# A change to a kernel

A Trainium2 kernel in raw Bass. Each change is traced through the code before it is run; then its result is given, and at the end why.

## The inputs

The reference program's inputs, by name, type and shape:

~~~text
x: float32 [4, 256, 512]
ctx_4096: float32 [4, 1601, 512]
L0_xattn_Wq: float32 [512, 512]
L0_xattn_Wk: float32 [512, 128]
L0_xattn_Wv: float32 [512, 128]
L0_xattn_Wo: float32 [512, 512]
L0_ffn_gate_w: float32 [16, 512]
L0_ffn_u: float32 [896, 512]
L0_ffn_g: float32 [896, 512]
L0_ffn_d: float32 [512, 896]
~~~

## The kernel

This version passes the check below. Parts that the changes do not touch are left out, as marked.

~~~python
from contextlib import ExitStack
import concourse.bass as bass
from concourse import mybir
F32 = mybir.dt.float32
F32R = mybir.dt.float32r
U32 = mybir.dt.uint32
ACT = mybir.ActivationFunctionType
ALU = mybir.AluOpType
AX = mybir.AxisListType
P = 128
B, S, D = 4, 256, 512
SK = 1601
C = D // P
HEADS, KV, HD = 32, 8, 16
REP = HEADS // KV
QC = REP * S
TILES = (SK + P - 1) // P
LAST = SK - (TILES - 1) * P
GROUPS = B * KV
NQ = QC // P
PIECES = 4
PIECE = 402
STARTS = [min(i * (PIECE - 2), SK - PIECE) for i in range(PIECES)]
UNITS = NQ * PIECES
PAIRS = UNITS // 2
FOUR = 4
E, INTER = 16, 56
F = E * INTER
# ... lines 29 to 32 left out
KROWS = 3 * HD
SROWS = KROWS + 2
HALF = QC // 2
ROWS = 64
KB = 1024
# ... lines 38 to 43 left out
AT_EARLY_END = AT_WORK + 23 * KB
AT_RES = AT_WORK + 17 * KB
AT_XN = AT_RES + 16 * KB
AT_WT = AT_XN + 32 * KB
# ... lines 48 to 57 left out
def k_base(nc):
    return (nc.sbuf_base + 63) // 64 * 64
def product(pe, out, lhsT, rhs, chunks, first=True, last=True, between=None):
    steps = [(p, q, c) for p, q in PARTS for c in chunks]
    for i, (p, q, c) in enumerate(steps):
        mm = pe.matmul(out, lhsT(p, c), rhs(q, c), start=first and i == 0,
# ... lines 64 to 67 left out
def project(nc, k):
    base = [k_base(nc) + AT_EARLY_END]
    def sb(name, shape, dt):
# ... lines 71 to 73 left out
        t = nc.alloc_sbuf_tensor_at(name, shape, dt, offset=base[0])
        base[0] += (size + 63) // 64 * 64
        return t
    def sem(name):
        return k.sem(name)
    wraw = sb("wraw", [P, C, D + 2 * P], F32)
    w = [sb(f"w{n}", [P, C, D + 2 * P], F32R) for n in ("hi", "lo")]
    tok = [sb(f"tok{i}", [P, 4, D], F32) for i in range(2)]
    tokT = [[k.at(f"tokT{n}{i}", [P, C, 4 * P], AT_TURNED + 8 * KB * (2 * i + j), F32R)
             for j, n in enumerate(("hi", "lo"))] for i in range(2)]
    out = [[sb(f"out{n}{i}", [P, 4 * P], F32R) for n in ("hi", "lo")] for i in range(2)]
    vT = k.at("vT", [P, 4 * P], AT_WO - 2 * KB)
# ... lines 86 to 89 left out
    assert base[0] - k_base(nc) <= AT_EXPAND
    band = [k.at(f"band{i}", [2 * E, F], AT_TURNED + 32 * KB + 4 * KB * i) for i in range(2)]
# ... lines 92 to 112 left out
    stored = [sem(f"stored{i}") for i in range(2)]
# ... lines 114 to 119 left out
    QU = 8
    X_TILES = B * S // P
# ... lines 122 to 134 left out
    def product_no(b, r):
        return 0 if is_first(b, r) else QU + 4 * b + r
    def x_tile(u, j):
        return 4 * (u + 1) + j
    def q_no(u, m):
        return 1 + 4 * u + m
    def sync(sp):
        def load_x(u):
            if u == 1:
                sp.wait_ge(turned, 4)
            sp.dma_start(tok[1 - u][:], x_tok[512 * u:512 * u + 512, :].rearrange("(t p) d -> p t d", p=P)
                         ).then_inc(tok_loaded[1 - u], 16)
        def load(b, r):
            if isinstance(b, int) and b == 0 and r < 2:
                if r == 1:
                    sp.wait_ge(turned, x_tile(1, 0))
            elif r < 2:
                sp.wait_ge(turned, first_tile(b - 1, r + 2) + tiles(r + 2))
            else:
                sp.wait_ge(turned, X_TILES + TILES * b + 4 * (r - 1))
            src = k.ctx[bass.ds(b, 1), 512 * r:512 * r + P * (tiles(r) - 1) + rows(r), :]
            sp.dma_start(tok[r % 2][0:rows(r), 0:tiles(r), :],
                         src.rearrange("o (t p) d -> p (o t) d", p=rows(r))).then_inc(tok_loaded[r % 2], 16)
# ... lines 158 to 174 stand in the diff
        load_weights(0, k.wv, D + P, D + 2 * P)
        load_weights(1, k.wk, D, D + P)
        load_x(0)
        load_weights(2, k.wq, 0, D)
        load_x(1)
        store_k(0, 0)
        load(0, 1)
        store_q(0)
        load(0, 2)
        store_q(1)
        load(0, 3)
        def batch(b):
            for r in range(4):
                load(b, r)
                if r < 3:
                    store_k(b - 1, r + 1)
            store_k(b, 0)
# ... lines 192 to 198 stand in the diff
        for raw, w_dram in ((k.g_raw, k.g), (k.u_raw, k.u)):
            sp.dma_start(raw[:], w_dram.rearrange("(m p) d -> p m d", p=P)).then_inc(k.gu_loaded, 16)
        for r in range(1, 4):
            store_k(B - 1, r)
    def gpsimd(pool):
        nc.gpsimd.memset(k.ident[:], 0.0).then_inc(id_zero, 1)
        pool.wait_ge(id_zero, 1)
        nc.gpsimd.affine_select(out=k.ident[:], in_=k.ident[:], compare_op=ALU.not_equal, fill=1.0, base=0,
                                pattern=[[-1, P]], channel_multiplier=1).then_inc(id_ready, 1)
        for i, (lo, hi) in enumerate(((D + P, D + 2 * P), (D, D + P), (0, D))):
            pool.wait_ge(w_loaded[i], 16)
            nc.gpsimd.tensor_copy(w[0][:, :, lo:hi], wraw[:, :, lo:hi]).then_inc(w_hi_done, 1)
            pool.wait_ge(w_hi_done, i + 1)
            nc.gpsimd.tensor_tensor(w[1][:, :, lo:hi], wraw[:, :, lo:hi], w[0][:, :, lo:hi].bitcast(F32),
                                    ALU.subtract).then_inc(w_ready, 1)
        pool.wait_ge(w_ready, 3)
        for i in range(2):
            k.fix_rows(pool, i)
        nc.gpsimd.memset(k.expand[:].bitcast(F32), 0.0).then_inc(consts, 1)
        nc.gpsimd.iota(k.expert_no[:], [[1, E]], base=0, channel_multiplier=0,
                       allow_small_or_imprecise_dtypes=True).then_inc(consts, 1)
# ... lines 220 to 222 left out
        for i in range(2):
            nc.gpsimd.affine_select(out=band[i][:], in_=band[i][:], compare_op=ALU.is_ge, fill=0.0,
                                    base=INTER * E * i, pattern=[[1, F]], channel_multiplier=-INTER
                                    ).then_inc(consts, 1)
            pool.wait_ge(consts, 5 + 2 * i)
            nc.gpsimd.affine_select(out=band[i][:], in_=band[i][:], compare_op=ALU.is_ge, fill=0.0,
                                    base=INTER - 1 - INTER * E * i, pattern=[[-1, F]], channel_multiplier=INTER
# ... lines 230 to 232 left out
    def tensor(pe):
        early = iter(range(UNITS))
        def row():
# ... lines 236 to 274 left out
        def unit(b, r, then, between=None):
# ... lines 276 to 280 left out
            product(pe, vt_bank[:, 0:cols], lambda p, c: w[p][:, c, D + P:D + 2 * P],
# ... lines 282 to 288 left out
            product(pe, kq_bank[r % 2][:, 0:cols], lambda p, c: w[p][:, c, D:D + P],
# ... lines 290 to 305 left out
        with pe.Fori(1, B - 1) as b:
            for r in range(4):
                unit(b, r, following(b, r))
        for r in range(4):
            unit(B - 1, r, following(B - 1, r) if r < 3 else None, row)
        for _ in range(UNITS):
            row()
    def scalar(act):
        act.sem_inc(v_free, 1)
        def turn_part(slot, j, t, np_, bank):
            act.wait_ge(turned, t + 1)
            src = turn_bank[bank].rearrange("p (c n) -> p c n", c=C)[:, :, 0:np_]
            nc.scalar.activation(tokT[slot][0][:, :, P * j:P * j + np_], src, ACT.Copy).then_inc(turn_hi, 1)
        def turn_x(u, some):
            if u == 1:
                act.wait_ge(kq_ready, 1)
            for j in some:
                turn_part(1 - u, j, x_tile(u, j), P, x_tile(u, j) % 3)
        def turn_ctx(b, r, some):
            if isinstance(b, int) and (b, r) == (0, 1):
                act.wait_ge(kq_ready, q_no(1, 0))
            elif some[0] == 0 and not is_first(b, r):
                act.wait_ge(kq_ready, QU + 4 * b + r - 1)
            for j in some[:tiles(r)]:
                turn_part(r % 2, j, first_tile(b, r) + j, rows(r), bank_no(r, j))
        def q_of(u, turn_next):
            for m in range(C):
# ... lines 333 to 339 stand in the diff
        def unit(b, r, then):
            if then:
                turn_ctx(*then, FIRST_TILES)
            n, np_ = tiles(r), rows(r)
            cols = P * (n - 1) + np_
            act.wait_ge(vt_ready, 4 * b + r + 1)
            nc.scalar.activation(vT[:, 0:cols], vt_bank[:, 0:cols], ACT.Copy).then_inc(vt_copied, 1)
            if is_first(b, r):
                turn_x(0, FIRST_TILES)
            if then and then[1] < 3:
# ... lines 350 to 356 stand in the diff
            act.wait_ge(v_ready, 4 * b + r + 1)
            dst = k.v[0:np_, bass.ds(2 * b, 2), 4 * r:4 * r + n, :].rearrange("p h t d -> p t h d")
            src = v_bank[0:np_, 0:P * n].rearrange("p (t h d) -> p t h d", t=n, h=2)
            nc.scalar.activation(dst, src, ACT.Copy).then_inc(v_free, 1)
        def std_of(u):
            act.wait_ge(var_ready, 4 * (u + 1))
            nc.scalar.activation(std[:, 4 * u:4 * u + 4], mean_var[:, 4 * u:4 * u + 4, 1], ACT.Sqrt,
                                 bias=k.eps[:]).then_inc(std_ready, 1)
        act.wait_ge(eps_ready, 1)
        turn_ctx(0, 0, range(4))
        std_of(0)
        unit(0, 0, None)
        std_of(1)
        q_of(0, lambda some: turn_x(1, some))
        q_of(1, lambda some: turn_ctx(0, 1, some))
        for r in range(1, 4):
            unit(0, r, following(0, r))
        with act.Fori(1, B - 1) as b:
            for r in range(4):
                unit(b, r, following(b, r))
        for r in range(4):
            unit(B - 1, r, following(B - 1, r) if r < 3 else None)
    def vector(dve):
        dve.sem_inc(k.rows_free, 3)
        def turn_part(slot, j, t, np_, bank):
            dve.wait_ge(turn_hi, t + 1)
            src = turn_bank[bank].rearrange("p (c n) -> p c n", c=C)[:, :, 0:np_]
            hi, lo = (tokT[slot][p][:, :, P * j:P * j + np_] for p in range(2))
            nc.vector.tensor_tensor(lo, src, hi.bitcast(F32), ALU.subtract).then_inc(turn_lo, 1)
        early = iter(range(UNITS))
        def row():
# ... lines 388 to 426 left out
                                        rstd[:, 4 * u + j:4 * u + j + 1], ALU.subtract, ALU.mult
                                        ).then_inc(ln_done, 1)
        def turn_x(u, some):
            for j in some:
                turn_part(1 - u, j, x_tile(u, j), P, x_tile(u, j) % 3)
        turn_ctx(0, 0, range(4))
        normalise(0)
        turn_x(0, FIRST_TILES)
        unit(0, 0, None)
        turn_x(0, LAST_TILE)
        normalise(1)
        q_of(0, lambda some: turn_x(1, some))
        q_of(1, lambda some: turn_ctx(0, 1, some))
        for r in range(1, 4):
            unit(0, r, following(0, r))
        with dve.Fori(1, B - 1) as b:
            for r in range(4):
                unit(b, r, following(b, r))
        for r in range(4):
            unit(B - 1, r, following(B - 1, r) if r < 3 else None, row)
# ... lines 447 to 453 stand in the diff
    def sb(name, shape, dt):
        size = 4
        for n in shape[1:]:
            size *= n
        t = nc.alloc_sbuf_tensor_at(name, shape, dt, offset=base[0])
        base[0] += (size + 63) // 64 * 64
        return t
    def sem(name):
        return k.sem(name)
    ks, qs = [None] * FOUR, [None] * FOUR
    def operands(i):
        ks[i] = sb(f"ks{i}", [P, SK], F32R)
        qs[i] = sb(f"qs{i}", [P, HALF], F32R)
    operands(0)
    piece_max = [sb(f"piece_max{i}", [P, UNITS], F32) for i in range(2)]
    neg_max = [sb(f"neg_max{i}", [P, NQ], F32) for i in range(2)]
    max_hi = [sb(f"max_hi{i}", [NQ, P], F32R) for i in range(2)]
    max_lo = [sb(f"max_lo{i}", [NQ, P], F32R) for i in range(2)]
    operands(1)
    assert base[0] - k_base(nc) <= AT_EARLY_END
    operands(2)
    assert base[0] - k_base(nc) <= AT_XN
    base[0] = k_base(nc) + AT_XN
    operands(3)
    base[0] = k_base(nc) + AT_PROBS
    vg = [sb(f"vg{i}", [P, TILES, 2 * HD], F32) for i in range(2)]
# ... lines 480 to 485 stand in the diff
    tick = sb("tick", [P, 1], F32)
    assert base[0] - k_base(nc) <= AT_GATE
    d_raw = k.at("d_raw", [P, C, F], AT_WO_PARTS)
    gate_raw = k.at("gate_raw", [E, D], AT_GATE_RAW)
    early_bank = [k.bank[:, i, :] for i in (3, 0, 1, 2)]
    score_bank = [k.bank[:, i, :] for i in range(3)]
    pv_bank = k.bank[:, 3, 0:S]
    row_bank = [k.bank[:, 4 + 2 * i:6 + 2 * i, :] for i in range(2)]
    fixed_rows = sem("fixed_rows")
    loaded = [sem(f"qk_loaded{i}") for i in range(FOUR)]
    max_loaded = [sem(f"max_loaded{i}") for i in range(FOUR)]
    rows_ready = sem("rows_ready")
    rows_free = sem("rows_free")
    max_ready = sem("max_ready")
    max_split = sem("max_split")
    scores_ready = sem("scores_ready")
    probs_ready = sem("probs_ready")
    v_ready = sem("vg_ready")
    pv_done = sem("pv_done")
# ... lines 505 to 510 stand in the diff
    att_ready = sem("att_ready")
    att_hi, att_lo = sem("att_hi"), sem("att_lo")
    d_loaded, gate_loaded, wo_loaded = sem("d_loaded"), sem("gate_loaded"), sem("wo_loaded")
    turned = sem("w_turned")
    copied = [sem(f"w_copied{i}") for i in range(2)]
    gate_lo = sem("gate_lo")
# ... lines 517 to 524 stand in the diff
    ONE_BANK = 8 + 8 + 6
    def keys(t):
        return P if t < TILES - 1 else LAST
    def units(part):
        return range(PAIRS * part // TILES, PAIRS * (part + 1) // TILES)
    def row_steps(g, i, t, last):
        ahead, part = divmod(t + AHEAD - TILES, TILES)
        g, i = g + 1 + ahead, i + 1 + ahead
        steps = []
        for u in units(part):
            if u == 3 and not (last and i > FOUR):
                steps.append((g - 1, i - 1, "max"))
            if not (last and i >= FOUR):
                steps.append((g, i, u))
        return steps
    def index(g, step, last=False):
        if step == "max":
            return UNITS + (PAIRS + 1) * g + (3 if not last else 0)
        return UNITS + (PAIRS + 1) * (g - 1) + step + (step >= 3)
    def early_bank_of(step):
        return early_bank[0 if step < ONE_BANK else 1 + (step - ONE_BANK) % 3]
    def first_rows(do):
        for part in range(AHEAD - TILES):
            for u in units(part):
# ... lines 549 to 575 left out
    def stage1_done(engine):
        engine.wait_ge(k.v_done, k.all_v)
        engine.wait_ge(k.v_free, k.all_v + 1)
        engine.wait_ge(k.kq_lo, k.all_kq)
        for i in range(2):
            engine.wait_ge(k.stored[i], k.all_stored)
    def fix_rows(pool, i):
        for low in (32, 96):
            nc.gpsimd.memset(ks[i][low:low + 32, :].bitcast(F32), 1.0).then_inc(fixed_rows, 1)
        pool.wait_ge(fixed_rows, 2 * (i + 1))
    def gpsimd(pool):
        stage1_done(pool)
        pool.wait_ge(k.consts, CONSTS)
        for i in range(2, FOUR):
            fix_rows(pool, i)
        for i in range(2):
            nc.gpsimd.memset(vg[i][:, :, HD:], 1.0).then_inc(fixed_rows, 1)
        for p in range(2):
            nc.gpsimd.memset(k.gateT[p][:, :, E:].bitcast(F32), 0.0).then_inc(fixed_rows, 1)
        def copy(h, i):
            for rows, t0, t1 in ((P, 0, TILES - 1), (LAST, TILES - 1, TILES)):
                src = k.v[0:rows, bass.ds(h + i // FOUR, 1), t0:t1, HD * (i % FOUR):HD * (i % FOUR + 1)]
                nc.gpsimd.tensor_copy(vg[i % 2][0:rows, t0:t1, 0:HD],
                                      src.rearrange("p o t d -> p (o t) d")).then_inc(v_ready, 1)
        def after():
            nc.gpsimd.tensor_tensor(tick[:], k.eps[:], k.eps[:], ALU.add)
# ... lines 602 to 607 stand in the diff
            pool.wait_ge(att_ready, h + 2)
            nc.gpsimd.tensor_copy(here[0], att[:]).then_inc(att_hi, 1)
            pool.wait_ge(att_hi, h + 1)
            after()
            nc.gpsimd.tensor_tensor(here[1], att[:], here[0].bitcast(F32), ALU.subtract).then_inc(att_lo, 1)
        pool.sem_inc(att_ready, 1)
        pool.sem_inc(att_lo, 1)
        copy(0, 0)
        copy(0, 1)
        pool.wait_ge(wo_loaded, 16)
        for i in range(2):
            pool.wait_ge(copied[i], (3 * FC + 1 - i) // 2)
        nc.gpsimd.tensor_copy(k.wo_part[0][:], k.wo_raw[:]).then_inc(wo_hi, 1)
        pool.wait_ge(wo_hi, 1)
        nc.gpsimd.tensor_tensor(k.wo_part[1][:], k.wo_raw[:], k.wo_part[0][:].bitcast(F32), ALU.subtract
                                ).then_inc(wo_lo, 1)
        def copy_next(h, i):
            pool.wait_ge(pv_done, TILES * (FOUR * h + i + 1))
            copy(h, i + 2)
        for i in range(FOUR):
            copy_next(0, i)
        with pool.Fori(1, TURNS - 1) as h:
            for i in range(FOUR):
                copy_next(h, i)
                if i == 2:
                    divide(h - 1)
        for i in range(FOUR - 2):
            copy_next(TURNS - 1, i)
        divide(TURNS - 2)
        divide(TURNS - 1)
    def load(sp, h, i):
# ... lines 639 to 684 stand in the diff
                sp.dma_start(inv[:, c, :], src).then_inc(inv_loaded, 16)
        stage1_done(sp)
        sp.dma_start(d_raw[:], k.d.rearrange("(c p) f -> p c f", p=P)).then_inc(d_loaded, 16)
        sp.dma_start(gate_raw[:], k.gate_w).then_inc(gate_loaded, 16)
        load(sp, 0, 2)
        load(sp, 0, 3)
        sp.dma_start(k.wo_raw[:], k.wo.rearrange("(c p) n -> p c n", p=P)).then_inc(wo_loaded, 16)
        put_max(0, 0)
        def group(h, i, first):
# ... lines 694 to 699 stand in the diff
        for i in range(FOUR):
            group(0, i, True)
        load_sums(0)
        with sp.Fori(1, TURNS - 1) as h:
            for i in range(FOUR):
                group(h, i, False)
            load_sums(h)
# ... lines 707 to 712 stand in the diff
                sp.wait_ge(scores_ready, 2 * TILES * (GROUPS - 1) + 1)
# ... lines 714 to 719 stand in the diff
        if step < ONE_BANK:
            pe.wait_ge(rows_free, step + 3)
        else:
            pe.wait_ge(rows_free, step + 1)
        if step == 0:
            pe.wait_ge(loaded[0], LOADS)
        j, piece, half = piece_of(step)
        rows = slice(ROWS * half, ROWS * half + KROWS)
        pe.matmul(early_bank_of(step)[:, 0:PIECE], qs[0][rows, P * j:P * (j + 1)],
                  ks[0][rows, STARTS[piece]:STARTS[piece] + PIECE], start=True, stop=True).then_inc(rows_ready, 1)
    def rows_step_pe(pe, g, i, step, last=False):
        bank = row_bank[index(i, step, last) % 2]
        if step == "max":
            pe.wait_ge(max_ready, g + 1)
        pe.wait_ge(rows_free, index(g, step, last) + 2)
        if step == "max":
            pe.transpose(bank[0:NQ, 0, 0:P], neg_max[i % 2][:], k.ident[:]).then_inc(rows_ready, 1)
            return
        if step == 0:
            pe.wait_ge(loaded[i % FOUR], LOADS * (g // FOUR + 1) if isinstance(g, int)
                       else LOADS // FOUR * (g - i % FOUR) + LOADS)
        for half in range(2):
            j, piece, half = piece_of(2 * step + half)
            rows = slice(ROWS * half, ROWS * half + KROWS)
            mm = pe.matmul(bank[:, half, 0:PIECE], qs[i % FOUR][rows, P * j:P * (j + 1)],
                           ks[i % FOUR][rows, STARTS[piece]:STARTS[piece] + PIECE], start=True, stop=True)
        mm.then_inc(rows_ready, 1)
    def tensor(pe):
        def rows_step(g, i, step, last=False):
# ... lines 749 to 755 stand in the diff
                    pe.wait_ge(probs_ready, HALVES * h + n - 1)
                elif n >= 3:
                    pe.wait_ge(probs_ready, HALVES * h + n - 2)
                pe.matmul(score_bank[n % HALVES % 3][0:keys(t), :],
                          ks[i % FOUR][ROWS * half:ROWS * half + SROWS, P * t:P * t + keys(t)],
                          qs[i % FOUR][ROWS * half:ROWS * half + SROWS, :], start=True, stop=True
                          ).then_inc(scores_ready, 1)
        def p_v(h, i, t):
            g, s = FOUR * h + i, TILES * i + t
            pe.wait_ge(probs_ready, 2 * (TILES * g + t + 1))
            if t == 0:
                pe.wait_ge(v_ready, 2 * (g + 1))
                pe.wait_ge(pv_free, g + 1)
            for j in range(REP):
                mm = pe.matmul(pv_bank[32 * j:32 * (j + 1), :], vg[i % 2][0:keys(t), t, :],
                               probs[s % FOUR][0:keys(t), S * j:S * (j + 1)],
                               start=t == 0, stop=t == TILES - 1)
            mm.then_inc(pv_done, 1)
        def slot(h, i, t, last):
            scores(h, i, t)
            steps = row_steps(FOUR * h + i, i, t, last)
# ... lines 777 to 779 left out
        def turn_weights(n):
            for at, loaded_sem, count in ((0, k.gu_loaded, 32), (2 * FC, d_loaded, 16), (3 * FC, gate_loaded, 16)):
                if n == at:
# ... lines 783 to 795 left out
        pe.wait_ge(k.kq_lo, k.all_kq)
        pe.wait_ge(k.v_free, k.all_v + 1)
# ... lines 798 to 808 left out
        with pe.Fori(0, TURNS - 1) as h:
            for i, t in turn_slots(False):
                slot(h, i, t, False)
        for i, t in turn_slots(True):
            slot(TURNS - 1, i, t, True)
        p_v(TURNS - 1, FOUR - 1, TILES - 1)
    def scalar(act):
        act.sem_inc(pv_free, 1)
        for i in range(2):
            act.sem_inc(pv_moved[i], MOVES)
# ... lines 819 to 823 left out
        def exponential(h, i, t):
            s = TILES * i + t
            for half in range(2):
                n = 2 * s + half
                act.wait_ge(scores_ready, HALVES * h + n + 1)
                nc.scalar.activation(probs[s % FOUR][0:keys(t), HALF * half:HALF * (half + 1)],
                                     score_bank[n % HALVES % 3][0:keys(t), :], ACT.Exp, scale=HD ** -0.5
                                     ).then_inc(probs_ready, 1)
        def take_pv(h, i):
            g = FOUR * h + i
            act.wait_ge(pv_done, TILES * (g + 1))
            act.wait_ge(pv_moved[i % 2], MOVES * (2 * h + i // 2 + 1))
            nc.scalar.activation(pv[i % 2][:], pv_bank, ACT.Copy).then_inc(pv_free, 1)
        exponential(0, 0, 0)
        with act.Fori(0, TURNS - 1) as h:
# ... lines 839 to 842 left out
        for i, t in turn_slots(True):
            exponential(TURNS - 1, i, t)
            if t == 0:
                take_pv(TURNS - 1, i - 1)
        take_pv(TURNS - 1, FOUR - 1)
    def invert(dve, turns):
        dve.wait_ge(sums_loaded, 16 * turns + 16)
        nc.vector.reciprocal(inv_sums[:], sums[:]).then_inc(inv_ready, 1)
# ... lines 851 to 854 left out
    def early_step_dve(dve, step):
        dve.wait_ge(rows_ready, step + 1)
        j, piece, half = piece_of(step)
        at = (NQ // 2 * half + j) * PIECES + piece
        nc.vector.tensor_reduce(piece_max[0][:, at:at + 1], early_bank_of(step)[:, 0:PIECE], AX.X, ALU.max
# ... lines 860 to 862 left out
    def rows_step_dve(dve, g, i, step, last=False):
        bank, n = row_bank[index(i, step, last) % 2], index(g, step, last)
        dve.wait_ge(rows_ready, n + 1)
        if step == "max":
            nc.vector.tensor_copy(max_hi[i % 2][:], bank[0:NQ, 0, 0:P]).then_inc(max_split, 1)
            dve.wait_ge(max_split, g + 1)
            nc.vector.tensor_tensor(max_lo[i % 2][:], bank[0:NQ, 0, 0:P], max_hi[i % 2][:].bitcast(F32),
# ... lines 870 to 876 left out
    def vector(dve):
# ... lines 878 to 880 left out
        def copy_weights(n):
            src = turned_bank(n).rearrange("p (c n) -> p c n", c=C)
            if n % 2:
                dve.wait_ge(turned, n + 1)
                nc.vector.tensor_copy(turned_home(n), src).then_inc(copied[1], 1)
        def row_and_weights(g, i, step):
            n = next(weights, None)
            if n is not None:
                copy_weights(n)
            rows_step(g, i, step)
        dve.wait_ge(k.v_done, k.all_v)
        dve.wait_ge(k.consts, CONSTS)
        first_rows(row_and_weights)
        for n in weights:
            copy_weights(n)
        n = W_UNITS - 1
        assert n % 2
        dve.wait_ge(copied[1], W_UNITS // 2)
        nc.vector.tensor_tensor(k.gateT[1][:, :, 0:E], turned_bank(n).rearrange("p (c n) -> p c n", c=C),
                                k.gateT[0][:, :, 0:E].bitcast(F32), ALU.subtract).then_inc(gate_lo, 1)
        stage1_done(dve)
        nc.vector.memset(sums[:], 1.0).then_inc(sums_loaded, 16)
        for g, ii, step in row_steps(0, 0, 0, False):
            rows_step(g, ii, step)
        with dve.Fori(0, TURNS - 1) as h:
# ... lines 906 to 923 stand in the diff
    k.att_lo, k.wo_lo, k.w_lo, k.pv_free, k.pv_moved = att_lo, wo_lo, w_lo, pv_free, pv_moved
    k.row_pieces = rows_free, index(GROUPS - 1, PAIRS - 1) + 1 + 3
    k.all_moved = MOVES * (2 * TURNS + 1)
    k.load, k.fix_rows, k.rows_free = load, fix_rows, rows_free
    k.early_step_pe, k.early_step_dve = early_step_pe, early_step_dve
    k.invert_last = lambda dve: invert(dve, TURNS)
    return Programs(sync, gpsimd, tensor, scalar, vector)
def mix(nc, k):
    def sem(name):
        return k.sem(name)
    T = S // P
    NT = B * T
    room = {"small": AT_WO, "more": AT_GATE_RAW}
    def tiny(name, shape, dt=F32, where="small"):
        size = 4
        for n in shape[1:]:
            size *= n
        t = k.at(name, shape, room[where], dt)
        room[where] += (size + 63) // 64 * 64
        return t
    xn = [tiny(f"xn{t}", [P, D]) for t in range(2)]
# ... lines 945 to 951 left out
    w1, w2, w = (tiny(f"w_{n}", [P, NT, E], where="more") for n in ("first", "second", "both"))
    wparts = tiny("wparts", [P, NT, 2 * E], where="more")
    assert room["small"] <= AT_TURNED and room["more"] <= AT_EXPAND
    ltT = k.at("ltT", [E, B * S], AT_ATT)
    wo_bank = [k.bank[:, i, :] for i in range(T)]
    turn_bank = [k.bank[:, 2 + i, :] for i in range(2)]
    lt_bank = [k.bank[:, 4 + i, 0:S] for i in range(2)]
# ... lines 959 to 977 left out
    def gpsimd(pool):
        pool.wait_ge(k.att_lo, GROUPS // FOUR + 1)
        nc.gpsimd.memset(k.wT[:].bitcast(F32), 0.0).then_inc(wt_zero, 1)
    def tensor(pe):
        def project_out(t):
# ... lines 983 to 987 left out
            product(pe, wo_bank[t % 2], lambda p, c: k.att[p][:, C * b + c, col:col + P],
                    lambda p, c: k.wo_part[p][:, c, :], range(C)).then_inc(wo_ready, 1)
        def turn(t):
            pe.wait_ge(xn_ready, t + 1)
            if t == 1:
                pe.wait_ge(k.pv_free, GROUPS + 1)
# ... lines 994 to 999 left out
        def logits_of(b):
# ... lines 1001 to 1005 left out
            product(pe, lt_bank[b % 2], lambda p, c: k.gateT[p][:, c, :],
                    lambda p, c: k.xnT[p][:, c, S * b:S * (b + 1)], range(C)).then_inc(lt_ready, 1)
# ... lines 1008 to 1016 left out
        logits_of(B - 1)
        for b in range(B):
# ... lines 1019 to 1029 left out
    def scalar(act):
# ... lines 1031 to 1034 left out
        for t in range(NT):
# ... lines 1036 to 1042 left out
            if b >= 0 and t % T == T - 1:
                act.wait_ge(lt_ready, b + 1)
                nc.scalar.activation(ltT[:, S * b:S * (b + 1)], lt_bank[b % 2][0:E, :], ACT.Copy
                                     ).then_inc(lt_copied, 1)
        b = B - 1
        act.wait_ge(lt_ready, b + 1)
        nc.scalar.activation(ltT[:, S * b:S * (b + 1)], lt_bank[b % 2][0:E, :], ACT.Copy).then_inc(lt_copied, 1)
# ... lines 1050 to 1056 left out
    def vector(dve):
# ... lines 1058 to 1077 left out
        def split(t):
            if t == 0:
                for i in range(2):
                    dve.wait_ge(k.pv_moved[i], k.all_moved)
            dve.wait_ge(turn_hi, t + 1)
            hi, lo = (k.xnT[p][:, :, P * t:P * (t + 1)] for p in range(2))
            V.tensor_tensor(lo, turn_bank[t % 2].rearrange("p (c n) -> p c n", c=C), hi.bitcast(F32),
# ... lines 1085 to 1101 left out
        def over(column):
            return column.broadcast_to([P, NT, E])
# ... lines 1104 to 1113 left out
        mark(V.tensor_tensor(prob[:], exps[:], over(inv_total[:].unsqueeze(2)), ALU.mult))
# ... lines 1115 to 1125 left out
        mark(V.tensor_tensor(share[:], top[:, :, 0:2], inv_two[:].unsqueeze(2).broadcast_to([P, NT, 2]), ALU.mult))
        numbers = k.expert_no[:].unsqueeze(1).broadcast_to([P, NT, E])
        for dst, n in ((w1, 0), (w2, 1)):
            mark(V.tensor_tensor(dst[:], numbers, over(at_f[:, :, n:n + 1]), ALU.is_equal))
        marked()
        for dst, n in ((w1, 0), (w2, 1)):
            mark(V.tensor_tensor(dst[:], dst[:], over(share[:, :, n:n + 1]), ALU.mult))
# ... lines 1133 to 1140 left out
def experts(nc, k):
    def sem(name):
        return k.sem(name)
    T = S // P
    h = [k.at(f"h_{n}", [P, FC, S], AT_ATT + 7 * KB * i, F32R) for i, n in enumerate(("hi", "lo"))]
    work = AT_ATT + 14 * KB
    BANK = (0, 1, 0, 1, 0, 1, 2)
    tanh = [k.at(f"tanh{i}", [P, S], work + KB * i) for i in range(3)]
    gated = k.at("gated", [P, S], work + 3 * KB)
    gated_up = k.at("gated_up", [P, S], work + 4 * KB)
    full = [k.at(f"h_full{i}", [P, S], work + KB * (5 + i)) for i in range(3)]
    gu_bank = [k.bank[:, i, :] for i in range(3)]
    share_bank = [k.bank[:, 3 + i, 0:S] for i in range(3)]
# ... lines 1154 to 1164 left out
    stored = sem("y_stored")
    def turn_slots():
        return [divmod(s, FC) for s in range(2, FC + 2)]
    def sync(sp):
        y = k.y.rearrange("b (t p) d -> p b t d", p=P)
        with sp.Fori(0, B) as b:
            sp.wait_ge(y_ready, T * (b + 1))
            sp.dma_start(y[:, bass.ds(b, 1)].rearrange("p o t d -> p (o t) d"),
                         k.res[:, bass.ds(T * b, T), :]).then_inc(stored, 16)
        sp.wait_ge(stored, 16 * B)
    def gate_up(pe, b, m):
        for i, w in enumerate((k.gT, k.uT)):
            product(pe, gu_bank[BANK[m]][:, S * i:S * (i + 1)], lambda p, c: w[p][:, c, P * m:P * (m + 1)],
                    lambda p, c: k.xnT[p][:, c, bass.ds(S * b, S)], range(C))
    def tensor(pe):
        def first(b, m):
# ... lines 1181 to 1184 left out
            pe.matmul(share_bank[BANK[m]], k.expand[:, P * m:P * (m + 1)], k.wT[:, bass.ds(S * b, S)],
                      start=True, stop=True).then_inc(gu_ready, 1)
        def second(b, m):
# ... lines 1188 to 1190 left out
            for t in range(T):
                mm = product(pe, down_bank[t], lambda p, c: h[p][:, c, P * t:P * (t + 1)],
                             lambda p, c: k.dT[p][:, c, :], [m], first=m == 0, last=m == FC - 1)
# ... lines 1194 to 1197 left out
        first(0, 0)
        first(0, 1)
        with pe.Fori(0, B - 1) as b:
            for i, m in turn_slots():
                first(b + i, m)
                second(b, FC * i + m - 2)
        for i, m in turn_slots():
            if i == 0:
                first(B - 1, m)
            second(B - 1, FC * i + m - 2)
    def scalar(act):
        def gate(b, m):
            act.wait_ge(gu_ready, FC * b + m + 1)
            nc.scalar.activation(tanh[BANK[m]][:], gu_bank[BANK[m]][:, 0:S], ACT.Tanh, scale=0.5
# ... lines 1212 to 1218 left out
        with act.Fori(0, B - 1) as b:
# ... lines 1220 to 1222 left out
        for m in range(2, FC):
            gate(B - 1, m)
            hi_part(B - 1, m - 1)
        hi_part(B - 1, FC - 1)
    def vector(dve):
        dve.sem_inc(down_free, 1)
        V = nc.vector
        def gate(b, m):
            n, i = FC * b + m, BANK[m]
            dve.wait_ge(tanh_ready, n + 1)
            V.scalar_tensor_tensor(gated[:], tanh[i][:], 1.0, gu_bank[i][:, 0:S], ALU.add, ALU.mult
                                   ).then_inc(gated_ready, 1)
            dve.wait_ge(gated_ready, n + 1)
            V.tensor_tensor(gated_up[:], gu_bank[i][:, S:2 * S], gated[:], ALU.mult).then_inc(up_ready, 1)
# ... lines 1237 to 1242 left out
        def output(b):
            dve.wait_ge(down_ready, b + 1)
            for t in range(T):
                res = k.res[:, bass.ds(T * b + t, 1), :].rearrange("p o d -> p (o d)")
# ... lines 1247 to 1252 left out
        with dve.Fori(0, B - 1) as b:
# ... lines 1254 to 1257 left out
        for m in range(2, FC):
            gate(B - 1, m)
            lo_part(B - 1, m - 1)
        lo_part(B - 1, FC - 1)
        output(B - 1)
    k.gate_up = gate_up
    return Programs(sync, None, tensor, scalar, vector)
def build(nc, x, ctx_4096, wq, wk, wv, wo, gate_w, u, g, d, y):
    with ExitStack() as ctx:
# ... lines 1267 to 1270 left out
        fixed = k_base(nc)
        def at(name, shape, offset, dt=F32):
            return nc.alloc_sbuf_tensor_at(name, shape, dt, offset=fixed + offset)
        k.at = at
        k.ident = at("ident", [P, P], AT_IDENT)
        k.eps = at("eps", [P, 1], AT_EPS)
        k.expert_no = at("expert_no", [P, E], AT_NUMBERS)
        k.g_raw, k.u_raw = (at(f"{n}_raw", [P, FC, D], AT_ATT + 14 * KB * i) for i, n in enumerate(("g", "u")))
        k.att = [at(f"att_{n}", [P, B * C, S], AT_ATT + 16 * KB * i, F32R) for i, n in enumerate(("hi", "lo"))]
        k.wo_raw = at("wo_raw", [P, C, D], AT_WO)
        k.wo_part = [at(f"wo_{n}", [P, C, D], AT_WO_PARTS + 8 * KB * i, F32R) for i, n in enumerate(("hi", "lo"))]
        shapes = [P, C, F], [P, C, F], [P, FC, D]
        k.gT_full, k.uT_full, k.dT_full = (at(f"{n}T_full", shape, AT_TURNED + 14 * KB * i)
                                           for i, (n, shape) in enumerate(zip("gud", shapes)))
        k.gT, k.uT, k.dT = ([at(f"{n}T_{p}", shape, start + 14 * KB * i, F32R)
                             for p, start in (("hi", AT_V), ("lo", AT_TURNED))]
                            for i, (n, shape) in enumerate(zip("gud", shapes)))
        k.gateT = [at(f"gateT_{n}", [P, C, P], AT_GATE + 2 * KB * i, F32R) for i, n in enumerate(("hi", "lo"))]
        k.expand = at("expand", [P, F], AT_EXPAND, F32R)
        k.res = at("res", [P, B * S // P, D], AT_RES)
# ... lines 1291 to 1300 stand in the diff
        stages = project(nc, k), attend(nc, k), mix(nc, k), experts(nc, k)
        block = ctx.enter_context(nc.Block())
        @block.sync
        def _(sp):
            for stage in stages:
                if stage.sync:
                    stage.sync(sp)
        @block.gpsimd
        def _(pool):
            for stage in stages:
                if stage.gpsimd:
                    stage.gpsimd(pool)
        @block.tensor
        def _(pe):
            for stage in stages:
                stage.tensor(pe)
        @block.scalar
        def _(act):
            for stage in stages:
                stage.scalar(act)
# ... lines 1321 to 1326 left out
_OUTS = [((B, S, D), 'float32')]
def kernel(**inputs):
# ... lines 1329 to 1334 left out
    for name in _INS:
        a = _np.ascontiguousarray(inputs[name])
        arrays[f"in_{name}_dram"] = a
        args.append(nc.dram_tensor(f"in_{name}_dram", a.shape, _mybir.dt.from_np(a.dtype), kind="ExternalInput").ap())
    for i, (shape, dtype) in enumerate(_OUTS):
        dt = _mybir.dt.from_np(_np.dtype(dtype))
        args.append(nc.dram_tensor(f"out_{i}_dram", shape, dt, kind="ExternalOutput").ap())
# ... lines 1342 to 1345 left out
~~~

## The check

Each version is built for the chip and then run in the instruction-level simulator with its race detector on. The run must end, and the outputs must be finite and agree with the reference within bounds. A version can fail by a data race, a semaphore race, a deadlock, NaN or inf, wrong values, a read of memory that it has not written, or a refusal by the build. The simulator fills memory that was never written with NaN and refuses most reads of bytes that still belong to an earlier tile.

## Change 1, to the kernel above

~~~diff
--- before.py
+++ after.py
@@ -158,17 +158,20 @@
         def store_k(b, r):
             sp.wait_ge(kq_lo, product_no(b, r) + 1)
             n = P * (tiles(r) - 1) + rows(r)
-            for part in range(2):
-                sp.dma_start(k.k_dram[part, bass.ds(P * b, P), 512 * r:512 * r + n],
-                             out[r % 2][part][:, 0:n].bitcast(F32)).then_inc(stored[r % 2], 16)
+            rows_ = k.k_dram[bass.ds(P * b, P), :, 512 * r:512 * r + n]
+            hi, lo = (part[:, 0:n].bitcast(F32) for part in out[r % 2])
+            sp.dma_start(rows_[:, 0:2, :], hi.unsqueeze(1).broadcast_to([P, 2, n])).then_inc(stored[r % 2], 16)
+            sp.dma_start(rows_[:, 2, :], lo).then_inc(stored[r % 2], 16)
         def store_q(u):
             for m in range(C):
                 n = q_no(u, m)
                 sp.wait_ge(kq_lo, n + 1)
-                for part in range(2):
-                    dst = k.q_dram[part, 2 * D * u:2 * D * (u + 1), :].rearrange("(b n) q -> n b q", b=2)
-                    sp.dma_start(dst[P * m:P * (m + 1)], out[n % 2][part][:].bitcast(F32)
-                                 .rearrange("p (b q) -> p b q", b=2)).then_inc(stored[n % 2], 16)
+                dst = k.q_dram[2 * D * u:2 * D * (u + 1), :, :].rearrange("(b n) c q -> n b c q", b=2)
+                dst = dst[P * m:P * (m + 1)]
+                hi, lo = (part[:].bitcast(F32).rearrange("p (b q) -> p b q", b=2) for part in out[n % 2])
+                for c in (0, 2):
+                    sp.dma_start(dst[:, :, c, :], hi).then_inc(stored[n % 2], 16)
+                sp.dma_start(dst[:, :, 1, :], lo).then_inc(stored[n % 2], 16)
         def load_weights(i, w_dram, lo, hi):
             sp.dma_start(wraw[:, :, lo:hi], w_dram.rearrange("(c p) n -> p c n", p=P)).then_inc(w_loaded[i], 16)
         load(0, 0)
@@ -192,7 +195,7 @@
         with sp.Fori(1, B - 1) as b:
             batch(b)
         for i in range(2):
-            sp.wait_ge(stored[i], 32 * (QU // 2 + 2))
+            sp.wait_ge(stored[i], 48 * QU // 2 + 32 * 2)
         for i in range(2):
             k.load(sp, 0, i)
         batch(B - 1)
@@ -333,7 +336,7 @@
                 n = q_no(u, m)
                 act.wait_ge(kq_ready, n + 1)
                 if n >= 2:
-                    act.wait_ge(stored[n % 2], 32 * (n // 2))
+                    act.wait_ge(stored[n % 2], 48 * (n // 2) - (0 if n % 2 else 16))
                 nc.scalar.activation(out[n % 2][0][:], kq_bank[n % 2], ACT.Copy).then_inc(kq_hi, 1)
                 if m > 0 and m < C - 1:
                     turn_next((FIRST_TILES, LAST_TILE)[m - 1])
@@ -350,7 +353,7 @@
                 turn_ctx(*then, LAST_TILE)
             act.wait_ge(kq_ready, product_no(b, r) + 1)
             if not is_first(b, r):
-                act.wait_ge(stored[r % 2], 32 * (QU // 2 + 2 * b + r // 2))
+                act.wait_ge(stored[r % 2], 48 * QU // 2 + 32 * (2 * b + r // 2))
             nc.scalar.activation(out[r % 2][0][:, 0:cols], kq_bank[r % 2][:, 0:cols], ACT.Copy).then_inc(kq_hi, 1)
             if is_first(b, r):
                 turn_x(0, LAST_TILE)
@@ -447,7 +450,7 @@
         for _ in range(UNITS):
             row()
     k.consts, k.stored, k.v_free, k.kq_lo, k.v_done = consts, stored, v_free, kq_lo, v_ready
-    k.all_stored, k.all_v, k.all_kq = 32 * (QU // 2 + 2 * B), 4 * B, QU + 4 * B
+    k.all_stored, k.all_v, k.all_kq = 48 * QU // 2 + 32 * 2 * B, 4 * B, QU + 4 * B
     return Programs(sync, gpsimd, tensor, scalar, vector)
 def attend(nc, k):
     base = [k_base(nc) + AT_WORK]
@@ -480,6 +483,7 @@
     probs = [sb(f"probs{i}", [P, QC], F32) for i in range(FOUR)]
     pv = [sb(f"pv{i}", [P, S], F32) for i in range(2)]
     sums = sb("sums", [P, FOUR * QC // P], F32)
+    assert base[0] - k_base(nc) <= AT_WT
     inv_sums = sb("inv_sums", [P, FOUR * QC // P], F32)
     inv = sb("inv", [P, 2, S], F32)
     att = sb("att", [P, 2, S], F32)
@@ -505,6 +509,7 @@
     pv_free = sem("pv_free")
     pv_moved = [sem(f"pv_moved{i}") for i in range(2)]
     sums_loaded = sem("sums_loaded")
+    att_loaded = sem("att_loaded")
     inv_ready = sem("inv_ready")
     inv_stored = sem("inv_stored")
     inv_loaded = sem("inv_loaded")
@@ -517,8 +522,8 @@
     wo_hi, wo_lo = sem("wo_hi"), sem("wo_lo")
     w_hi, w_lo = sem("w_hi"), sem("w_lo")
     TURNS = GROUPS // FOUR
-    LOADS = 16 * 10
-    MOVES = 16 * (REP + 1)
+    LOADS = 16 * 4
+    MOVES = 16
     HALVES = 2 * FOUR * TILES
     FIXED = 2 * FOUR + 4
     AHEAD = TILES + 6
@@ -602,6 +607,7 @@
         def divide(h):
             here = [x[:, bass.ds(2 * h, 2), :] for x in k.att]
             pool.wait_ge(att_lo, h + 1)
+            pool.wait_ge(att_loaded, 32 * (h + 1))
             pool.wait_ge(inv_loaded, 32 * (h + 1))
             after()
             nc.gpsimd.tensor_tensor(att[:], here[1].bitcast(F32), inv[:], ALU.mult).then_inc(att_ready, 1)
@@ -639,46 +645,38 @@
         g = FOUR * h + i
         if isinstance(h, int) and h == 0:
             sp.wait_ge(fixed_rows, 2 * (i + 1))
+        k_rows = k.k_dram[bass.ds(HD * g, HD), :, :].rearrange("d c s -> (d c) s")
+        q_rows = REP * HD * g
         for half in range(2):
-            at = ROWS * half
-            for row, part, n in ((0, 0, 2), (2 * HD, 1, 1)):
-                sp.dma_start(ks[i][at + row:at + row + n * HD, :].bitcast(F32),
-                             k.k_dram[part, bass.ds(HD * g, HD), :].partition_broadcast(n)
-                             ).then_inc(loaded[i], 16)
-            for row, part in ((0, 0), (HD, 1), (2 * HD, 0)):
-                src = k.q_dram[part, bass.ds(REP * HD * g + HALF // S * HD * half, HALF // S * HD), :]
-                sp.dma_start(qs[i][at + row:at + row + HD, :].bitcast(F32).rearrange("d (h q) -> d h q", q=S),
-                             src.rearrange("(h d) q -> d h q", d=HD)).then_inc(loaded[i], 16)
+            at = slice(ROWS * half, ROWS * half + KROWS)
+            sp.dma_start(ks[i][at, :].bitcast(F32), k_rows).then_inc(loaded[i], 16)
+            src = k.q_dram[bass.ds(q_rows + HALF // S * HD * half, HALF // S * HD), :, :]
+            sp.dma_start(qs[i][at, :].bitcast(F32).rearrange("r (h q) -> r h q", q=S),
+                         src.rearrange("(h d) c q -> (d c) h q", d=HD)).then_inc(loaded[i], 16)
     def sync(sp):
         def put_max(g, i, last=False):
             sp.wait_ge(rows_free, index(g, "max", last) + 1 + 3)
             for n, src in enumerate((max_hi, max_lo)):
-                for half in range(2):
-                    row = ROWS * half + KROWS + n
-                    sp.dma_start(qs[i % FOUR][row:row + 1, :].bitcast(F32).rearrange("o (j q) -> o j q", q=P),
-                                 src[i % 2][NQ // 2 * half:NQ // 2 * (half + 1), :].bitcast(F32)
-                                 ).then_inc(max_loaded[i % FOUR], 16)
+                sp.dma_start(qs[i % FOUR][KROWS + n::ROWS, :].bitcast(F32).rearrange("a (j q) -> a j q", q=P),
+                             src[i % 2][:].bitcast(F32)).then_inc(max_loaded[i % FOUR], 16)
         def put_pv(h, i):
             sp.wait_ge(pv_free, FOUR * h + i + 2)
-            for j in range(REP):
-                row = 64 * (i % 2) + HD * j
-                sp.dma_start(k.att[1][row:row + HD, bass.ds(2 * h + i // 2, 1), :].bitcast(F32)
-                             .rearrange("p o q -> p (o q)"), pv[i % 2][32 * j:32 * j + HD, :]
-                             ).then_inc(pv_moved[i % 2], 16)
-            if i == 0:
-                sp.wait_ge(sums_loaded, 16 * (h + 1))
-            sp.dma_start(k.sums_dram[REP * i:REP * (i + 1), :], pv[i % 2][HD::32, :]).then_inc(pv_moved[i % 2], 16)
+            sp.dma_start(k.pv_dram[bass.ds(P * (FOUR * h + i), P), :], pv[i % 2][:]).then_inc(pv_moved[i % 2], 16)
         def load_sums(h):
             for i in range(2):
                 sp.wait_ge(pv_moved[i], MOVES * (2 * h + 3))
-            sp.wait_ge(inv_ready, h + 1)
-            sp.dma_start(sums[:], k.sums_dram.rearrange("(a n) (b q) -> (a n b) q", a=2, b=8)
-                         ).then_inc(sums_loaded, 16)
-        def replicate(h):
+            sp.wait_ge(att_ready, h + 1)
+            heads = k.pv_dram[bass.ds(P * FOUR * h, P * FOUR), :].rearrange("(n r) q -> n r q", r=2 * HD)
+            sp.dma_start(sums[:], heads[:, HD, :].rearrange("n (b q) -> n b q", b=8)).then_inc(sums_loaded, 16)
+            for c in range(2):
+                sp.dma_start(k.att[1][:, bass.ds(2 * h + c, 1), :].rearrange("p o q -> p (o q)").bitcast(F32),
+                             heads[8 * c:8 * (c + 1), 0:HD, :]).then_inc(att_loaded, 16)
+        def store_inv(h):
             sp.wait_ge(inv_ready, h + 2)
             sp.wait_ge(att_ready, h + 1)
             sp.dma_start(k.inv_dram.rearrange("(a n) (b q) -> (a n b) q", a=2, b=8), inv_sums[:]
                          ).then_inc(inv_stored, 16)
+        def replicate(h):
             sp.wait_ge(inv_stored, 16 * (h + 1))
             for c in range(2):
                 src = k.inv_dram[8 * c:8 * (c + 1), :].unsqueeze(1).broadcast_to([8, HD, S])
@@ -694,6 +692,8 @@
             put_max(FOUR * h + i + 1, i + 1)
             sp.wait_ge(scores_ready, 2 * TILES * (FOUR * h + i + 1))
             load(sp, h + 1, i)
+            if i == 0 and not first:
+                store_inv(h - 1)
             if i == 1 and not first:
                 replicate(h - 1)
             put_pv(h, i)
@@ -707,6 +707,8 @@
         for i in range(FOUR):
             if i < FOUR - 1:
                 put_max(GROUPS - FOUR + i + 1, i + 1, last=i == FOUR - 2)
+            if i == 0:
+                store_inv(TURNS - 2)
             if i == 1:
                 replicate(TURNS - 2)
             if i == FOUR - 1:
@@ -714,6 +716,7 @@
                 sp.dma_start(k.res[:], k.x.rearrange("b (t p) d -> p (b t) d", p=P)).then_inc(k.x_loaded, 16)
             put_pv(TURNS - 1, i)
         load_sums(TURNS - 1)
+        store_inv(TURNS - 1)
         replicate(TURNS - 1)
         sp.wait_ge(inv_loaded, 32 * TURNS)
     def early_step_pe(pe, step):
@@ -749,7 +752,7 @@
             rows_step_pe(pe, g, i, step, last)
         def scores(h, i, t):
             if t == 0:
-                pe.wait_ge(max_loaded[i % FOUR], 64 * (h + i // FOUR + 1))
+                pe.wait_ge(max_loaded[i % FOUR], 32 * (h + i // FOUR + 1))
             for half in range(2):
                 n = 2 * (TILES * i + t) + half
                 if n >= HALVES:
@@ -906,18 +909,18 @@
             for i, t in turn_slots(False):
                 for g, ii, step in row_steps(FOUR * h + i, i, t, False):
                     rows_step(g, ii, step)
-                if (i, t) == (0, 8):
+                if (i, t) == (0, 10):
                     invert(dve, h)
         for i, t in turn_slots(True):
             for g, ii, step in row_steps(FOUR * (TURNS - 1) + i, i, t, True):
                 rows_step(g, ii, step, ii == FOUR - 1)
-            if (i, t) == (0, 8):
+            if (i, t) == (0, 10):
                 invert(dve, TURNS - 1)
         dve.wait_ge(scores_ready, 2 * TILES * (GROUPS - 2))
         dve.wait_ge(v_ready, 2 * GROUPS)
         for i, (w, parts) in enumerate(((k.gT_full, k.gT), (k.uT_full, k.uT), (k.dT_full, k.dT))):
             if i == 2:
-                dve.wait_ge(max_loaded[FOUR - 1], 64 * TURNS)
+                dve.wait_ge(max_loaded[FOUR - 1], 32 * TURNS)
             nc.vector.tensor_copy(parts[0][:], w[:]).then_inc(w_hi, 1)
             dve.wait_ge(w_hi, i + 1)
             nc.vector.tensor_tensor(parts[1][:], w[:], parts[0][:].bitcast(F32), ALU.subtract).then_inc(w_lo, 1)
@@ -1291,10 +1294,10 @@
         k.xnT = [at(f"xnT_{n}", [P, C, B * S], AT_XN + 16 * KB * i, F32R) for i, n in enumerate(("hi", "lo"))]
         k.wT = at("wT", [P, B * S], AT_WT, F32R)
         k.v = at("v", [P, 2 * B, TILES, REP * HD], AT_V)
-        k.k_dram = nc.dram_tensor("k_parts", [2, GROUPS * HD, SK], F32, kind="Internal").ap()
-        k.q_dram = nc.dram_tensor("q_parts", [2, B * D, S], F32, kind="Internal").ap()
-        k.sums_dram, k.inv_dram = (nc.dram_tensor(n, [FOUR * REP, S], F32, kind="Internal").ap()
-                                   for n in ("sums", "inv_sums_dram"))
+        k.k_dram = nc.dram_tensor("k_parts", [GROUPS * HD, 3, SK], F32, kind="Internal").ap()
+        k.q_dram = nc.dram_tensor("q_parts", [B * D, 3, S], F32, kind="Internal").ap()
+        k.pv_dram = nc.dram_tensor("raw_pv", [GROUPS * P, S], F32, kind="Internal").ap()
+        k.inv_dram = nc.dram_tensor("inv_sums_dram", [FOUR * REP, S], F32, kind="Internal").ap()
         k.sem = lambda name: ctx.enter_context(nc.semaphore(name))
         k.gu_loaded = ctx.enter_context(nc.semaphore("gu_loaded"))
         k.x_loaded = ctx.enter_context(nc.semaphore("x_loaded"))
~~~

### Trace

1. Diff, in order.
- `store_k`/`store_q`: k_dram becomes [512,3,1601] and q_dram [2048,3,256]. A k store is 2 DMAs (32), a q store 3 DMAs (48).
- `stored` thresholds change in SP, ACT and `all_stored`.
- `attend`: a bound on `sums`, new `att_loaded`, LOADS 64, MOVES 16.
- `divide` waits on `att_loaded`.
- `load`: 4 DMAs. `put_max`: 2 DMAs with partition step 64. `put_pv`: one DMA to `pv_dram`.
- `load_sums` also fills att[1]. `store_inv` is split from `replicate`.
- `max_loaded` counts in 32s. `invert` moves to slot (0,10).

2. Do the operand rows still pair up? k components are hi, hi, lo; q writes hi to c 0 and 2, lo to c 1. Row 3d+c gives hi·hi, hi·lo, lo·hi, the old three products in another order. `"(h d) c q -> (d c) h q"` has d stride 768 = 3·256, so (d c) merges into 48 rows = KROWS, and the destination is [48,2,256]. k_rows is [48,1601]. Rows 48 and 49 stay for the maxima.

3. `stored` by hand. Product 0 puts 32 on stored[0].
- n=2 waits 48-16=32. n=3 waits 48, from n=1. n=4 waits 80=32+48. n=8 waits 176=32+144.
- After q: stored[1]=192, stored[0]=224.
- (0,1) waits 192; (0,2) waits 192+32=224; (0,3) waits 224=192+32; (1,0) waits 256=224+32; (1,1) waits 256.
- The end is 192+64·4=448 on each: slot 0 has 32+192+7·32=448, slot 1 has 192+8·32=448.

Each ACT wait equals everything issued on that semaphore, because the next store needs the write that follows the wait. Partial DMA counts therefore cannot satisfy it.

4. SP's early wait is 192+64=256. On stored[0] that covers (0,0), (0,2) and all even q; on stored[1] (0,1), (0,3) and odd q. The later stores (1,0) and (1,1) follow ACT waits of 256 themselves. Groups 0 and 1 read k rows 0..31 and q rows 0..127, all covered.

5. Loads: two halves times two DMAs = 64 = LOADS. For g=4h+i the register form gives 16·4h+64=64(h+1). The `"max"` transfer: `qs[48+n::64]` names partitions 48+n and 112+n, viewed [2,4,128]; the source is [8,128] with rows 0..3 for half 0. Is the shape mismatch legal? Both partition dims lead, neither side steps partitions in a later dim, and both have 1024 elements. The old pair [1,4,128] against [4,128], and `inv[:, c, :]` against [8,16,256], already rely on element order. The source keeps its own dim 0, which is what the Trainium skill requires in its DMA page. `max_loaded` rises 32 per group, matching `32 * (h + i // FOUR + 1)` and 32·TURNS.

6. `put_pv`: is all of `pv` written? vg supplies 32 columns for each j, so all 128 bank partitions are written, and the Copy takes them. pv_moved starts at 16 and gains 16 for each of two uses a turn. `take_pv(h,i)` needs 16(2h+i//2+1), which matches. all_moved = 16·17. pv_dram has 32·128 rows and every group has its own, so no overwrite exists there, which closes the removed `sums_loaded` wait as far as DRAM is concerned.

7. `load_sums(h)`: both pv_moved reach 16(2h+3), everything through turn h. heads is [16,32,256], n=4i+j. Row HD=16 holds the sum; partition 8n+b in `sums` matches inv_dram's later layout. For c=0, n 0..7 land at partition 16n = 64(i%2)+16j, the old place. Counts: 4096 = 16·8·32 and 128·256 = 8·16·256.

8. Removed wait `inv_ready, h + 1`: is `sums` still free? For h≥1, SP itself passed `store_inv(h-1)`, waiting inv_ready h+1, so invert(h) has read. For h=0, att_ready 1 comes only from `pool.sem_inc`. invert(0) reads the memset `sums` at DVE slot (0,10). SP reaches `load_sums(0)` after pv (0,3), which needs scores of group 3, max_loaded[3], and `put_max(3)` waiting rows_free. With AHEAD-TILES=6, group g+1's max is taken at t=10 of group g, so group 3's max is in slot (2,10), later on DVE than invert(0). VectorE is strict FIFO and, by the Trainium skill's VectorE page, the next op, if held, starts only after the pipe empties. That page warns that this does not make a following read of fresh data safe; here it is an old read, with dozens of ops behind it, before the overwrite. The memset finished before invert(0)'s own wait of 16. Ordered through a long chain rather than a direct wait.

9. Is inv_sums overwritten while `store_inv` reads it? invert(h) waits for load_sums(h-1), which waits att_ready h: divide(h-2), after inv_loaded, after inv_stored of h-2. The new att_ready wait closes this. inv_dram: `store_inv(h)` waits att_ready h+1, after replicate(h-1) landed. `inv` likewise, through the same wait. att_loaded 32(h+1) cannot be filled by turn h+1, since that load waits att_ready h+2.

10. Deadlock? Turn h: SP `put_max(4h+1)` needs the max step in DVE slot (0,10), issued before invert(h) there. invert(h) needs load_sums(h-1), already issued by SP. Then store_inv(h-1), replicate(h-1), put_pv(h,1), and so on. Pool runs divide(h-1) after pv_done of (h,2), giving att_ready h+1, which load_sums(h) wants at the turn's end. Last turn: store_inv(6) at i=0 has invert(7) at (0,10); load_sums(7) needs att_ready 8 from divide(6), after only two copies; store_inv(7) needs the last invert, which needs sums_loaded from load_sums(7). No cycle. The place of `invert_last` is left out but unchanged.

11. New bound: vg 3328 + probs 16384 + pv 2048 + sums 128 = 21888 B after AT_PROBS, against AT_WT = AT_WORK+65 KB = 66560. It needs AT_PROBS ≤ AT_WORK+44672. operands(3) ends at 33792+6464+2048=42304, so room is there, but AT_PROBS's line is left out, so that total cannot be closed. DMA sources with broadcast (`unsqueeze(1)`) are legal repeats of a source.

12. Weighing: no count, layout or wait cycle is broken. The riskiest new access is the DMA write of `sums` in load_sums(0) against invert(0)'s read; `sp.wait_ge(pv_moved[i], MOVES * (2 * h + 3))` with the rows_free chain behind it closes it. Residual doubts are that long chain in the race detector and the unseen AT_PROBS. The forecast is a pass.

Verdict before the run: it passes the check (chance of passing: 80 in 100).

### Result

The version passed the check. It also gave the right result on a Trainium2 chip.

## Why change 1 passed

A near version failed with a semaphore race:

~~~text
SemaphoreRace: SP (I-647) increments semaphore 151:att_loaded from 32 to 48 and is not ordered after Pool (I-878)'s wait for it >= 32, which can be met by SP (I-425) (incremented it to 16), SP (I-426) (incremented it to 32) and also by SP (I-426) (incremented it to 32) and this update: on hardware the wait may pass after either.
~~~

From that version to this one:

~~~diff
--- before.py
+++ after.py
@@ -666,4 +666,5 @@
             for i in range(2):
                 sp.wait_ge(pv_moved[i], MOVES * (2 * h + 3))
+            sp.wait_ge(att_ready, h + 1)
             heads = k.pv_dram[bass.ds(P * FOUR * h, P * FOUR), :].rearrange("(n r) q -> n r q", r=2 * HD)
             sp.dma_start(sums[:], heads[:, HD, :].rearrange("n (b q) -> n b q", b=8)).then_inc(sums_loaded, 16)
~~~

The easiest place to break is `att_loaded`. `divide(h)` on Pool waits for `32 * (h + 1)`, and every `load_sums` adds two increments of 16 to the same semaphore. `load_sums(h)` has `sp.wait_ge(att_ready, h + 1)` after its `pv_moved` waits and before its first DMA. `att_ready` starts at 1 through `pool.sem_inc(att_ready, 1)`, and each `divide` adds one from the multiply that follows its `att_loaded` wait. So `load_sums(1)` needs `att_ready` 2, which only `divide(0)` gives, after its wait for 32 has passed.

The near version lacks that one line. There `load_sums(1)` waited only for `pv_moved`, and `store_inv(0)` asks for `att_ready` 1, which `sem_inc` alone meets. In the message, I-425 and I-426, likely the two loads of turn 0, bring the count to 32; I-647, likely the first of turn 1, takes it to 48 while Pool's wait for 32 may still be pending.

The message is a case of the rule: an increment ordered neither after a wait nor after the increments that the wait counted may help to meet it. The Trainium skill's DMA page gives the hardware reason: engines finish independently, so a later DMA's early completions can fill the count.

The trace in hindsight. The forecast was right. Step 9 decided it: "att_loaded 32(h+1) cannot be filled by turn h+1, since that load waits att_ready h+2". That is the exact race of the near version. Step 12 names another access as riskiest, `sums` in `load_sums(0)` against `invert(0)`. The recount upholds its chain: `t + 6` gives part 3 at t=10, so group 3's max falls in slot (2,10), after `invert(0)`. The pass settles for the checker that this long chain orders the write and that the build accepts the `KROWS + n::ROWS` transfer. Whether the 21888 bytes fit below `AT_WT` rested on the left-out `AT_PROBS`; the assertion held. Step 10 rested on the left-out place of `invert_last`; the run ended.

To carry over. When a change puts successive turns' DMAs on one cumulative semaphore and the consumer waits on it each turn, check that the next turn's first DMA waits either for the increments that the consumer's wait counts or for something the consumer signals only after its own wait. A wait met by an initial `sem_inc` does not give either order.
